# A change to a kernel

A Trainium2 kernel in Tile. Each change is traced through the code before it is run; then its result is given, and at the end why.

## The inputs

The reference program's inputs, by name, type and shape:

~~~text
x: float32 [128, 128, 2048]
itok_B_0_15: int32 [128]
itok_B_8_3872: int32 [128]
L0_cond_weights: float32 [16, 128, 128]
L1_cond_log_dt: float32 [128]
L1_cond_C: float32 [128, 64, 2]
L1_cond_log_A_real: float32 [128, 64]
L1_cond_A_imag: float32 [128, 64]
L1_cond_D: float32 [128]
~~~

## The kernel

This version passes the check below.

~~~python
import math
from contextlib import ExitStack, nullcontext
import concourse.bass as bass
import concourse.tile as tile
from concourse import mybir
from concourse.masks import make_identity
F32 = mybir.dt.float32
FR = mybir.dt.float32r
I32 = mybir.dt.int32
U8 = mybir.dt.uint8
AF = mybir.ActivationFunctionType
ALU = mybir.AluOpType
PSUM = bass.MemoryType.PSUM
DRAM = bass.MemoryType.DRAM
P = 128
NB = 128
T = 2048
SEGS = (4, 4)
NSEG = len(SEGS)
HG = 8
NPIECE = 16
NREP = 32
FILL = (3, 3)
PRIO = 200
PACE = 4
GEN1 = 5
PINS = "av"
SWAP = [k ^ 1 for k in range(32)]
NST = 64
SEG0 = [2 * P * sum(SEGS[:k]) for k in range(NSEG)]
MAGIC = 12582912.0
LOG2E = 1.4426950408889634
LN2_HI = 0.693359375
LN2_LO = -2.12194440e-4
def _inv2pi():
    v = 1.0 / (2.0 * math.pi)
    c1 = math.floor(v * 2**14) / 2**14
    c2 = math.floor((v - c1) * 2**26) / 2**26
    return c1, c2, v - c1 - c2
C1, C2, C3 = _inv2pi()
def _body(ctx, tc, x, cond, lens, w0, log_dt, cmat, log_ar, a_im, dvec, out):
    nc = tc.nc
    H = P
    const = ctx.enter_context(tc.tile_pool(name="const", bufs=1))
    dram = ctx.enter_context(tc.tile_pool(name="dram", bufs=1, space=DRAM))
    ps_y = ctx.enter_context(tc.tile_pool(name="ps_y", bufs=1, space=PSUM))
    ps_u = ctx.enter_context(tc.tile_pool(name="ps_u", bufs=2, space=PSUM))
    ps_a = ctx.enter_context(tc.tile_pool(name="ps_a", bufs=4, space=PSUM))
    xin_pool = ctx.enter_context(tc.tile_pool(name="xin", bufs=3))
    wb_pool = ctx.enter_context(tc.tile_pool(name="wb", bufs=4))
    xt_d = [dram.tile([H, P, n, P], F32, name=f"xt{s}") for s, n in enumerate(2 * m for m in SEGS)]
    kp_d = dram.tile([H, 383], F32, name="kp_d")
    rep_d = [dram.tile([NREP, HG, 383], F32, name=f"rep{g}") for g in range(H // HG)]
    tab_d = dram.tile([H // HG, P, 6, HG * 16], F32, name="tab_d")
    car_d = [dram.tile([H, P, NB], F32, name=f"car{s}") for s in range(NSEG - 1)]
    ident = const.tile([P, P], F32, name="ident")
    make_identity(nc, ident)
    lr = const.tile([P, H], F32, name="lr")
    li = const.tile([P, H], F32, name="li")
    mask = [const.tile([P, 2, m, NB], U8, name=f"mask{s}") for s, m in enumerate(SEGS)]
    gidx = const.tile([1, NB], I32, name="gidx")
    wsb = const.tile([P, 16, P], F32, name="wsb")
    def bcast(src, n):
        return bass.AP(tensor=src.tensor, offset=src.offset, ap=[[0, P], [1, n]])
    pinned = [False]
    picks = []
    def pin(ins):
        return tc.keep_in_program_order(ins) if pinned[0] else ins
    def dma(*args):
        return pin(nc.sync.dma_start(*args))
    def mm(*args, **kw):
        return pin(nc.tensor.matmul(*args, **kw))
    def tr(*args):
        return pin(nc.tensor.transpose(*args))
    def acopy(*args):
        return pina(nc.scalar.copy(*args))
    def vec(op, *args):
        return pinv(getattr(nc.vector, op)(*args))
    def pina(ins):
        return tc.keep_in_program_order(ins) if pinned[0] and "a" in PINS else ins
    def pinv(ins):
        return tc.keep_in_program_order(ins) if pinned[0] and "v" in PINS else ins
    class First:
        def __init__(self, s, pools):
            self.s, self.pools = s, pools
            self.nch = 2 * SEGS[s]
            self.bs = P // self.nch
            self.ng = NB // self.bs
            self.banks = self.nch // 4
            self.xb = 8 // self.nch
            self.n = NB * self.banks
            self.at = 0
            self.fetched = 0
            self.xi, self.wb = {}, {}
            self.stage = None
        def fetch(self):
            s, b0 = self.s, self.fetched * self.xb
            if b0 >= NB:
                return
            assert self.fetched <= (self.at // self.banks) // self.xb + 2
            self.fetched += 1
            ts = self.nch * P
            xi = xin_pool.tile([P, self.xb, ts], F32, tag="xi", name=f"xi{s}_{b0}")
            dma(xi, x[b0 : b0 + self.xb, :, SEG0[s] : SEG0[s] + ts].rearrange("b c t -> c b t"))
            for k in range(self.xb):
                b = b0 + k
                wb = wb_pool.tile([P, P], F32, tag="wb", name=f"wb{s}_{b}")
                with tc.issue_after(picks[-4].ins) if len(picks) >= 4 else nullcontext():
                    at = nc.gpsimd.value_load(gidx[0:1, b : b + 1], min_val=0, max_val=15 * P)
                    picks.append(
                        pin(nc.gpsimd.tensor_copy(wb, wsb.rearrange("p k d -> p (k d)")[:, bass.ds(at, P)]))
                    )
                self.xi[b], self.wb[b] = xi[:, k], wb
        def unit(self, ahead=2):
            b, half = divmod(self.at, self.banks)
            g, bi = divmod(b, self.bs)
            if bi == 0 and half == 0:
                self.stage = self.pools[g % len(self.pools)].tile([P, H, self.nch, self.bs], F32, tag="stage", name=f"stage{self.s}_{g}")
            while self.fetched <= b // self.xb + ahead and self.fetched * self.xb < NB:
                self.fetch()
            ps = ps_a.tile([P, 4, P], F32, tag="aux", name=f"l0_{self.s}_{b}_{half}")
            for k in range(4):
                c = half * 4 + k
                mm(ps[:, k, :], self.xi[b][:, c * P : (c + 1) * P], self.wb[b], start=True, stop=True)
            acopy(self.stage[:, :, half * 4 : half * 4 + 4, bi].rearrange("p d c -> p c d"), ps)
            self.at += 1
            if bi == self.bs - 1 and half == self.banks - 1:
                stores.extend((self.s, g, self.stage, k) for k in range(NPIECE))
    stores = []
    def store():
        if stores:
            s, g, stage, k = stores.pop(0)
            q = H // NPIECE
            hs = slice(k * q, (k + 1) * q)
            dma(
                xt_d[s][hs, :, g, :].rearrange("h t n -> t h n"),
                stage[:, hs].rearrange("p h c b -> p h (c b)"),
            )
    def prep(pool, tabp):
        v = nc.vector
        def small(name, w=NST, dt=F32, tag=None):
            return pool.tile([P, w], dt, tag=tag or name, name=name)
        nc.sync.dma_start(wsb, w0.rearrange("k c d -> c k d"))
        v.tensor_tensor(wsb, wsb, ident[:, None, :].to_broadcast([P, 16, P]), ALU.add)
        nc.sync.dma_start(gidx, cond.rearrange("(o b) -> o b", o=1))
        v.tensor_scalar(gidx, gidx, P, None, ALU.mult)
        yield
        lni = small("ci2", NB, I32)
        nc.sync.dma_start(lni, bcast(lens, NB))
        lnf = small("lnf", NB)
        v.tensor_copy(lnf, lni)
        ti = small("ti", T // P, I32)
        nc.gpsimd.iota(ti, [[P, T // P]], base=0, channel_multiplier=1)
        tf = small("tf", T // P)
        v.tensor_copy(tf, ti)
        for s in range(NSEG):
            for c in range(2 * SEGS[s]):
                k = SEG0[s] // P + c
                v.tensor_scalar(mask[s][:, c % 2, c // 2, :], lnf, tf[:, k : k + 1], None, ALU.is_gt)
        yield
        ldt = small("ldt", 1)
        nc.sync.dma_start(ldt, log_dt.rearrange("(h o) -> h o", o=1))
        cc = small("cc", 2 * NST)
        nc.sync.dma_start(cc, cmat.rearrange("h n r -> h (n r)"))
        la = small("la")
        nc.sync.dma_start(la, log_ar)
        ai = small("ai")
        nc.sync.dma_start(ai, a_im)
        def exp_parts(xv, w, tag):
            n, r, u = (pool.tile([P, 16 * NST], F32, tag="b4", bufs=6, name=f"e{k}_{tag}")[:, :w] for k in range(3))
            v.tensor_scalar(r, xv, -87.0, 88.0, ALU.max, ALU.min)
            v.tensor_scalar(n, r, LOG2E, MAGIC, ALU.mult, ALU.add)
            v.tensor_scalar(n, n, -MAGIC, None, ALU.add)
            v.scalar_tensor_tensor(r, n, -LN2_HI, r, ALU.mult, ALU.add)
            v.scalar_tensor_tensor(r, n, -LN2_LO, r, ALU.mult, ALU.add)
            v.tensor_scalar(u, r, 1.0 / 5040, None, ALU.mult)
            for k in (720, 120, 24, 6, 2):
                v.scalar_tensor_tensor(u, u, 1.0 / k, r, ALU.add, ALU.mult)
            v.scalar_tensor_tensor(r, u, 1.0, r, ALU.add, ALU.mult)
            sc = pool.tile([P, 16 * NST], I32, tag="b4", bufs=6, name=f"i_{tag}")
            v.tensor_scalar(sc[:, :w], n, 127.0, 8388608.0, ALU.add, ALU.mult)
            return r, sc[:, :w].bitcast(F32)
        def rnd(dst, src, grid=1.0):
            v.tensor_scalar(dst, src, MAGIC * grid, None, ALU.add)
            v.tensor_scalar(dst, dst, -MAGIC * grid, None, ALU.add)
        dt = small("dt", 1)
        p_, s_ = exp_parts(ldt, 1, "dt")
        v.scalar_tensor_tensor(dt, p_, 1.0, s_, ALU.add, ALU.mult)
        ea = small("ea")
        p_, s_ = exp_parts(la, NST, "la")
        v.scalar_tensor_tensor(ea, p_, 1.0, s_, ALU.add, ALU.mult)
        re = small("re")
        v.tensor_scalar(re, ea, dt[:, 0:1], -1.0, ALU.mult, ALU.mult)
        th = small("th")
        v.tensor_scalar(th, ai, dt[:, 0:1], None, ALU.mult)
        yield
        th1r = small("th1", NST, FR)
        v.tensor_copy(th1r, th)
        th1 = th1r.bitcast(F32)
        th2 = small("th2")
        v.tensor_sub(th2, th, th1)
        a0 = small("a0")
        a1 = small("a1")
        a2 = small("a2")
        fhi = small("fhi")
        flo = small("flo")
        v.tensor_scalar(a0, th1, C1, None, ALU.mult)
        rnd(a1, a0)
        v.tensor_sub(a0, a0, a1)
        v.tensor_scalar(a1, th2, C1, None, ALU.mult)
        v.scalar_tensor_tensor(a1, th1, C2, a1, ALU.mult, ALU.add)
        v.tensor_scalar(a2, th2, C2, None, ALU.mult)
        v.scalar_tensor_tensor(a2, th, C3, a2, ALU.mult, ALU.add)
        v.tensor_add(fhi, a0, a1)
        rnd(fhi, fhi, 2.0**-12)
        v.tensor_sub(a0, a0, fhi)
        v.tensor_add(a0, a0, a1)
        v.tensor_add(flo, a0, a2)
        yield
        NP9 = 9 * NST
        ang = pool.tile([P, 2, NP9], F32, tag="ang", name="ang")
        g = ang[:, 0, :]
        q = ang[:, 1, :]
        for k in range(9):
            v.tensor_scalar(g[:, k * NST : (k + 1) * NST], fhi, float(2**k), None, ALU.mult)
        rnd(q, g)
        v.tensor_sub(g, g, q)
        for k in range(9):
            gk = g[:, k * NST : (k + 1) * NST]
            v.scalar_tensor_tensor(gk, flo, float(2**k), gk, ALU.mult, ALU.add)
        rnd(q, g)
        v.tensor_sub(g, g, q)
        v.tensor_scalar(q, g, 0.25, None, ALU.add)
        tmp = pool.tile([P, 16 * NST], F32, tag="b4", bufs=6, name="tmp9")[:, :NP9]
        rnd(tmp, q)
        v.tensor_sub(q, q, tmp)
        v.tensor_scalar(ang, ang, 2.0 * math.pi, None, ALU.mult)
        v.tensor_scalar(ang, ang, -3.1415925, 3.1415925, ALU.max, ALU.min)
        yield
        sh = small("sh")
        nc.scalar.activation(sh, g[:, :NST], AF.Sin, scale=0.5)
        nc.scalar.activation(ang, ang, AF.Sin)
        sn, cs = g, q
        rem = pool.tile([P, 16 * NST], F32, tag="b4", bufs=6, name="rem")[:, :NP9]
        for k in range(9):
            v.tensor_scalar(rem[:, k * NST : (k + 1) * NST], re, float(2**k), None, ALU.mult)
        p_, s_ = exp_parts(rem, NP9, "mag")
        er = small("er")
        v.tensor_scalar(a0, s_[:, :NST], -1.0, None, ALU.add)
        v.tensor_mul(a1, p_[:, :NST], s_[:, :NST])
        v.tensor_add(a0, a0, a1)
        v.tensor_mul(a0, a0, cs[:, :NST])
        v.tensor_mul(a1, sh, sh)
        v.scalar_tensor_tensor(er, a1, -2.0, a0, ALU.mult, ALU.add)
        v.scalar_tensor_tensor(rem, p_, 1.0, s_, ALU.add, ALU.mult)
        v.tensor_mul(sn, sn, rem)
        v.tensor_mul(cs, cs, rem)
        yield
        def pw(k):
            return cs[:, k * NST : (k + 1) * NST], sn[:, k * NST : (k + 1) * NST]
        ccv = cc.rearrange("p (n r) -> p n r", r=2)
        c0, c1 = ccv[:, :, 0], ccv[:, :, 1]
        ei = pw(0)[1]
        nr, ni, csr, csi, cpr = (
            small(n, tag=t) for n, t in (("nr", "th"), ("ni", "th2"), ("csr", "flo"), ("csi", "la"), ("cpr", "re"))
        )
        cpi = small("cpi")
        v.tensor_mul(nr, c0, er)
        v.tensor_mul(a0, c1, ei)
        v.tensor_sub(nr, nr, a0)
        v.tensor_mul(ni, c0, ei)
        v.tensor_mul(a0, c1, er)
        v.tensor_add(ni, ni, a0)
        den = small("den", tag="fhi")
        v.tensor_mul(den, ea, ea)
        v.tensor_mul(a0, ai, ai)
        v.tensor_add(den, den, a0)
        v.tensor_mul(csr, ni, ai)
        v.tensor_mul(a0, nr, ea)
        v.tensor_sub(csr, csr, a0)
        v.tensor_mul(csi, ni, ea)
        v.tensor_mul(a0, nr, ai)
        v.tensor_add(csi, csi, a0)
        v.tensor_scalar(csi, csi, -1.0, None, ALU.mult)
        v.reciprocal(a1, den)
        v.tensor_mul(csr, csr, a1)
        v.tensor_mul(csi, csi, a1)
        yield
        def cmul(o_r, o_i, x_r, x_i, y_r, y_i, t):
            v.tensor_mul(o_r, x_r, y_r)
            v.tensor_mul(t, x_i, y_i)
            v.tensor_sub(o_r, o_r, t)
            v.tensor_mul(o_i, x_r, y_i)
            v.tensor_mul(t, x_i, y_r)
            v.tensor_add(o_i, o_i, t)
        l1r, l1i = pw(0)
        cmul(cpr, cpi, csr, csi, l1r, l1i, a0)
        gr, gi, hr, hi, zr, zi = (pool.tile([P, 16, NST], F32, tag="b4", bufs=6, name=f"pw{k}") for k in range(6))
        def scratch():
            return pool.tile([P, 8, NST], F32, tag="t2", name="ctmp")
        def cmul16(o, x, y):
            y = [a[:, None, :].to_broadcast([P, 8, NST]) for a in y]
            ctmp = scratch()
            for k in range(2):
                c = slice(8 * k, 8 * k + 8)
                cmul(o[0][:, c], o[1][:, c], x[0][:, c], x[1][:, c], *y, ctmp)
        def powers(o_r, o_i, k0):
            ctmp = scratch()
            v.memset(o_r[:, 0, :], 1.0)
            v.memset(o_i[:, 0, :], 0.0)
            b_r, b_i = pw(k0)
            v.tensor_copy(o_r[:, 1, :], b_r)
            v.tensor_copy(o_i[:, 1, :], b_i)
            for lev in range(1, 4):
                n = 2**lev
                b_r, b_i = (a[:, None, :].to_broadcast([P, n, NST]) for a in pw(k0 + lev))
                cmul(o_r[:, n : 2 * n, :], o_i[:, n : 2 * n, :], o_r[:, :n, :], o_i[:, :n, :],
                     b_r, b_i, ctmp[:, :n, :])
        powers(gr, gi, 0)
        yield
        powers(hr, hi, 4)
        yield
        def emit_table(idx, rows, name):
            tab = tabp.tile([P, H, 16], F32, tag="tab", name=f"tab_{name}")
            for qd in range(4):
                asm = pool.tile([P, 4, NST, 2], F32, tag="t2", name=f"asm_{name}_{qd}")
                for r, (src, f) in enumerate(rows):
                    v.tensor_scalar(asm[:, :, :, r], src[:, qd * 4 : qd * 4 + 4, :], f, None, ALU.mult)
                pt = ps_y.tile([P, 4, H], F32, tag=f"y{qd % 2}", name=f"pt_{name}_{qd}")
                for k in range(4):
                    nc.tensor.transpose(pt[:, k, :], asm[:, k].rearrange("p n r -> p (n r)"), ident)
                nc.scalar.copy(tab[:, :, qd * 4 : qd * 4 + 4].rearrange("p h k -> p k h"), pt)
                yield tab
            if idx is not None:
                nc.sync.dma_start(
                    tab_d[:, :, idx, :].rearrange("g p n -> p g n"),
                    tab.rearrange("p (g h) k -> p g (h k)", h=HG),
                )
        def run_table(holder, *args):
            for tab in emit_table(*args):
                holder[0] = tab
                yield
        hold = [None]
        yield from run_table(hold, 4, ((hr, 2.0), (hi, -2.0)), "a1c")
        a1c = hold[0]
        cmul16((zr, zi), (gr, gi), (csr, csi))
        yield
        yield from run_table(hold, None, ((zr, 1.0), (zi, 1.0)), "cg")
        cg = hold[0]
        zt = pool.tile([P, 127], F32, tag="zt", name="zt")
        v.memset(zt, 0.0)
        nc.sync.dma_start(kp_d[:, 0:127], zt)
        d1 = pool.tile([1, H], F32, tag="d1", name="d1")
        nc.sync.dma_start(d1, dvec.rearrange("(o h) -> o h", o=1))
        v.tensor_scalar(d1, d1, 1.0, None, ALU.add)
        for q4 in range(4):
            kp = ps_u.tile([16, 32, 16], F32, tag="u", name=f"kp{q4}")
            hq = slice(q4 * 32, q4 * 32 + 32)
            for k in range(32):
                h = q4 * 32 + k
                nc.tensor.matmul(kp[:, k, :], a1c[:, h, :], cg[:, h, :], start=True, stop=True)
            ksb = pool.tile([16, 32, 16], F32, tag="t2", name=f"ksb{q4}")
            nc.scalar.copy(ksb, kp)
            v.tensor_add(ksb[0:1, :, 0], ksb[0:1, :, 0], d1[:, hq])
            nc.sync.dma_start(kp_d[hq, 127:383].rearrange("h (i j) -> i h j", j=16), ksb)
            yield
        cmul16((zr, zi), (hr, hi), (cpr, cpi))
        yield
        yield from run_table(hold, 0, ((gr, 1.0), (gr, 1.0)), "gr")
        yield from run_table(hold, 1, ((gi, 1.0), (gi, 1.0)), "gi")
        yield from run_table(hold, 2, ((zr, 1.0), (zi, 1.0)), "a1b")
        yield from run_table(hold, 3, ((zi, -1.0), (zr, 1.0)), "a2b")
        yield from run_table(hold, 5, ((hi, -2.0), (hr, -2.0)), "a2c")
        asm = pool.tile([P, 4, NST, 2], F32, tag="t2", name="asm_l")
        b_r, b_i = pw(8)
        for r in range(2):
            v.tensor_copy(asm[:, 0, :, r], b_r)
            v.tensor_scalar(asm[:, 1, :, r], b_i, 2.0 * r - 1.0, None, ALU.mult)
        pt = ps_y.tile([P, 4, H], F32, tag="y0", name="pt_l")
        for k in range(2):
            nc.tensor.transpose(pt[:, k, :], asm[:, k].rearrange("p n r -> p (n r)"), ident)
        nc.scalar.copy(lr, pt[:, 0, :])
        nc.scalar.copy(li, pt[:, 1, :])
        yield
    stage_pool = ctx.enter_context(tc.tile_pool(name="stage", bufs=1))
    with ExitStack() as st:
        stage_pool0 = st.enter_context(tc.tile_pool(name="stage0", bufs=1))
        prep_pool = st.enter_context(tc.tile_pool(name="prep", bufs=1))
        tab_pool = st.enter_context(tc.tile_pool(name="tabp", bufs=2))
        gen = prep(prep_pool, tab_pool)
        next(gen)
        first = First(0, (stage_pool0, stage_pool))
        done = False
        for k in range(first.n):
            first.unit()
            store()
            if k % PACE == 0 and not done and next(gen, 0) == 0:
                done = True
        for _ in gen:
            pass
        for _ in range(2):
            store()
    with ExitStack() as st:
        xs_pool = st.enter_context(tc.tile_pool(name="xs", bufs=3))
        s_pool = st.enter_context(tc.tile_pool(name="st", bufs=2))
        xr_pool = st.enter_context(tc.tile_pool(name="xr", bufs=3))
        o_pool = st.enter_context(tc.tile_pool(name="o", bufs=2))
        w_pool = st.enter_context(tc.tile_pool(name="wts", bufs=2))
        g_pool = st.enter_context(tc.tile_pool(name="gen", bufs=1))
        units = [(s, h) for s in range(NSEG) for h in range(H)]
        U = {}
        def w_load(s, h0):
            if s == 0 and h0 % HG == 0:
                dma(
                    rep_d[h0 // HG],
                    bass.AP(tensor=kp_d[0:1, 0:1].tensor, offset=kp_d[h0 : h0 + 1, 0:1].offset,
                            ap=[[0, NREP], [383, HG], [1, 383]]),
                )
            if h0 % HG == 0:
                tabs = w_pool.tile([P, 6, HG, 16], F32, tag="tabs", name=f"tabs{s}_{h0}")
                dma(tabs.rearrange("p a h k -> p a (h k)"), tab_d[h0 // HG])
                U["tabs"] = tabs
            traw = g_pool.tile([P, 2, 256], F32, tag="traw", bufs=2, name=f"traw{s}_{h0}")
            for q in range(0, P, NREP):
                r0 = rep_d[h0 // HG][0:1, h0 % HG : h0 % HG + 1, 127 - q : 128 - q]
                dma(
                    traw[q : q + NREP],
                    bass.AP(tensor=r0.tensor, offset=r0.offset, ap=[[HG * 383 - 1, NREP], [383, 2], [1, 256]]),
                )
            U[(s, h0, "l")] = (U["tabs"], traw)
        def w_gen(s, h0):
            tabs, traw = U[(s, h0, "l")]
            k0 = h0 % HG
            tmp = g_pool.tile([P, 2, 16, 16], F32, tag="gtmp", name=f"gtmp{s}_{h0}")
            d3 = [P, 16, 16]
            made = []
            for a1, a2, rev, name in ((2, 3, True, "bt"), (4, 5, False, "cr")):
                o = g_pool.tile([P, 2, 16, 16], F32, tag=name, name=f"{name}{s}_{h0}")
                made.append(o)
                if name == "cr":
                    U[(s, h0, "g")] = (traw, *made)
                for k in range(2):
                    x1, x2, g1, g2 = (tabs[:, i, k0 + k, :] for i in (a1, a2, 0, 1))
                    if rev:
                        x1, x2, g1, g2 = (a[:, ::-1] for a in (x1, x2, g1, g2))
                    i1, i2 = (a[:, :, None].to_broadcast(d3) for a in (x1, x2))
                    j1, j2 = (a[:, None, :].to_broadcast(d3) for a in (g1, g2))
                    yield pin(nc.gpsimd.tensor_tensor(o[:, k], i1, j1, ALU.mult))
                    yield pin(nc.gpsimd.tensor_tensor(tmp[:, k], i2, j2, ALU.mult))
                yield pin(nc.gpsimd.tensor_tensor(o, o, tmp, ALU.add))
        gens = []
        def gen_some(k):
            while gens and k > 0:
                if next(gens[0], None) is None:
                    gens.pop(0)
                else:
                    k -= 1
        def w_parts(s, h0, name, shape, src):
            hi = w_pool.tile(shape, FR, tag=name + "h", name=f"{name}h{s}_{h0}")
            acopy(hi, src)
            lo = w_pool.tile(shape, FR, tag=name + "l", name=f"{name}l{s}_{h0}")
            for k in range(2):
                w = U.setdefault((s, h0 + k, "w"), {})
                w[name + "h"], w[name + "l"] = hi[:, k], lo[:, k]
            return lambda: vec("tensor_sub", lo, src, hi.bitcast(F32))
        def w_split_b(s, h0):
            bt = U[(s, h0, "g")][1]
            pb = ps_a.tile([P, 2, 2, P], F32, tag="aux", name=f"pb{s}_{h0}")
            for k in range(2):
                for half in range(2):
                    tr(pb[:, k, half, :], bt[:, k, half * 8 : half * 8 + 8, :].rearrange("p i j -> p (i j)"), ident)
            los.append(w_parts(s, h0, "b", [P, 2, 2, P], pb))
        def w_split_tc(s, h0):
            traw, bt, cr = U.pop((s, h0, "g"))
            U.pop((s, h0, "l"))
            los.append(w_parts(s, h0, "t", [P, 2, 256], traw))
            los.append(w_parts(s, h0, "c", [P, 2, 256], cr.rearrange("p h i j -> p h (i j)")))
        los = []
        def w_split_lo():
            if los:
                return los.pop(0)()
        def load(u):
            s, h = u
            nch = 2 * SEGS[s]
            xr = xr_pool.tile([P, nch, P], F32, tag="xr", name=f"xr{s}_{h}")
            dma(xr, xt_d[s][h])
            U[(*u, "xr")] = xr
        def carry_load(u):
            s, h = u
            sr = s_pool.tile([P, SEGS[s], NB], F32, tag="sr", bufs=3, name=f"sr{s}_{h}")
            if s > 0:
                dma(sr[:, 0, :], car_d[s - 1][h])
            U[(*u, "sr")] = sr
        def split_x(u):
            s, h = u
            m = SEGS[s]
            bs = P // (2 * m)
            xr = U.pop((*u, "xr")).rearrange("p g (c r b) -> p g c r b", r=2, b=bs)
            xp = xs_pool.tile([P, 2, m, NB], F32, tag="xp", bufs=4, name=f"xp{s}_{h}")
            for r in range(2):
                acopy(
                    xp[:, r].rearrange("p c (g b) -> p c g b", b=bs),
                    xr[:, :, :, r, :].rearrange("p g c b -> p c g b"),
                )
            U[(*u, "x")] = xp
        def split_h(u):
            s, h = u
            xp = U[(*u, "x")]
            xh = xs_pool.tile([P, 2, SEGS[s] * NB], FR, tag="xh", name=f"xh{s}_{h}")
            for r in range(2):
                acopy(xh[:, r], xp[:, r].rearrange("p c b -> p (c b)"))
            U[(*u, "x")] = (xp, xh)
        def split_lo(u):
            s, h = u
            xp, xh = U[(*u, "x")]
            xl = xs_pool.tile([P, 2, SEGS[s] * NB], FR, tag="xl", name=f"xl{s}_{h}")
            U[(*u, "x")] = (xp, xh, xl)
            for r in range(2):
                yield vec("tensor_sub", xl[:, r], xp[:, r].rearrange("p c b -> p (c b)"), xh[:, r].bitcast(F32))
        def bmm(u):
            w = U[(*u, "w")]
            xp, xh, xl = U[(*u, "x")]
            pu = ps_u.tile([P, SEGS[u[0]], NB], F32, tag="u", name=f"u{u[0]}_{u[1]}")
            puf = pu.rearrange("p c b -> p (c b)")
            ops = [(w["bh"], xh), (w["bh"], xl), (w["bl"], xh)]
            k = 0
            for r in range(2):
                for a, b in ops:
                    mm(puf, a[:, r, :], b[:, r, :], start=k == 0, stop=k == 5, skip_group_check=True)
                    k += 1
            U[(*u, "u")] = pu
        def chain(u, k, fill=lambda: None):
            s, h = u
            last = k == SEGS[s] - 1
            if k >= SEGS[s] or (last and s == NSEG - 1):
                return
            pu, sr = U[(*u, "u")], U[(*u, "sr")]
            dst = sr[:, k + 1, :] if not last else s_pool.tile([P, NB], F32, tag="co", bufs=3, name=f"co{s}_{h}")
            if s == 0 and k == 0:
                acopy(dst, pu[:, k, :])
            else:
                sw = s_pool.tile([P, NB], F32, tag="sw", name=f"sw{s}_{h}_{k}")
                vec("stream_shuffle", sw, sr[:, k, :], SWAP)
                vec("scalar_tensor_tensor", dst, sr[:, k, :], lr[:, h : h + 1], pu[:, k, :], ALU.mult, ALU.add)
                fill()
                vec("scalar_tensor_tensor", dst, sw, li[:, h : h + 1], dst, ALU.mult, ALU.add)
                fill()
            if last:
                U[(*u, "co")] = dst
        def carry_store(u):
            s, h = u
            co = U.pop((*u, "co"), None)
            if co is not None:
                dma(car_d[s][h], co)
        def ssplit(u):
            s, h = u
            m = SEGS[s]
            sr = U[(*u, "sr")]
            k0 = 1 if s == 0 else 0
            sh = s_pool.tile([P, m, NB], FR, tag="sh", name=f"sh{s}_{h}")
            sl = s_pool.tile([P, m, NB], FR, tag="sl", name=f"sl{s}_{h}")
            acopy(sh[:, k0:], sr[:, k0:])
            pin(nc.gpsimd.tensor_sub(sl[:, k0:], sr[:, k0:], sh[:, k0:].bitcast(F32)))
            U[(*u, "s")] = (sh, sl, k0)
        def tmm(u, part):
            w = U[(*u, "w")]
            xp, xh, xl = U[(*u, "x")]
            if part == 0:
                U[(*u, "y")] = tuple(
                    ps_y.tile([P, SEGS[u[0]], NB], F32, tag=f"y{r}", name=f"y{r}_{u[0]}_{u[1]}") for r in range(2)
                )
            dst, c, r, start = ((0, 0, 0, True), (1, 1, 0, True), (1, 0, 1, False))[part]
            d = U[(*u, "y")][dst].rearrange("p c b -> p (c b)")
            for k, (a, b) in enumerate(((w["th"], xh), (w["th"], xl), (w["tl"], xh))):
                mm(d, a[:, c * P : (c + 1) * P], b[:, r, :], start=start and k == 0, stop=False, skip_group_check=True)
        def cmm(u, par):
            w = U[(*u, "w")]
            sh, sl, k0 = U[(*u, "s")]
            d = U[(*u, "y")][par][:, k0:].rearrange("p c b -> p (c b)")
            for k, (a, b) in enumerate(((w["ch"], sh), (w["ch"], sl), (w["cl"], sh))):
                mm(d, a[:, par * P : (par + 1) * P], b[:, k0:].rearrange("p c b -> p (c b)"),
                   start=False, stop=k == 2, skip_group_check=True)
        def merge(u, par):
            xp = U[(*u, "x")][0]
            vec("copy_predicated", xp[:, par], mask[u[0]][:, par], U[(*u, "y")][par])
        def outz(u, part):
            s, h = u
            nch = 2 * SEGS[s]
            if part >= nch // 2:
                return
            xp = U[(*u, "x")][0]
            if part == 0:
                U[(*u, "o")] = o_pool.tile([P, nch, P], F32, tag="o", name=f"o{s}_{h}")
            if part % 2 == 0:
                U[(*u, "z")] = ps_a.tile([P, 4, P], F32, tag="aux", name=f"z{s}_{h}_{part}")
            o, z = U[(*u, "o")], U[(*u, "z")]
            for k in range(2):
                c = 2 * part + k
                tr(z[:, c % 4, :], xp[:, c % 2, c // 2, :], ident)
            if part % 2 == 1:
                acopy(o[:, part * 2 - 2 : part * 2 + 2, :], z)
        def out_store(u):
            s, h = u
            o = U[(*u, "o")]
            dma(out[:, h, SEG0[s] : SEG0[s] + 2 * P * SEGS[s]], o.rearrange("p c t -> p (c t)"))
            for key in ("w", "x", "u", "sr", "s", "y", "o", "z"):
                U.pop((*u, key), None)
        n = len(units)
        def at(i, f, *args):
            if 0 <= i < n:
                f(units[i], *args)
        def pair(i, f):
            if 0 <= i < n and units[i][1] % 2 == 0:
                f(*units[i])
        pinned[0] = True
        for i in (0, 2):
            pair(i, w_load)
        gens.append(w_gen(0, 0))
        gen_some(99)
        for i in range(4):
            at(i, load)
        for i in range(3):
            at(i, carry_load)
            at(i, split_x)
            at(i, split_h)
        for i in range(2):
            for _ in split_lo(units[i]):
                pass
        pair(0, w_split_b)
        pair(0, w_split_tc)
        for _ in range(3):
            w_split_lo()
        pair(4, w_load)
        gens.append(w_gen(0, 2))
        gen_some(99)
        at(0, bmm)
        for k in range(4):
            at(0, chain, k)
        at(0, ssplit)
        first = None
        for i, u in enumerate(units):
            s, h = u
            if h == 0 and s + 1 < NSEG:
                first = First(s + 1, (stage_pool,))
                period = (H - 8) // first.ng
            todo = 0
            if first is not None:
                g, ph = divmod(h, period)
                if g < first.ng:
                    nf = FILL[s]
                    np_ = period - nf
                    if ph < np_:
                        want = NPIECE - (NPIECE * (ph + 1)) // np_
                        while len(stores) > want:
                            store()
                        if ph == np_ - 1:
                            while first.fetched * first.xb < min(NB, first.at // first.banks + 3 * first.xb):
                                first.fetch()
                    else:
                        ph -= np_
                        todo = (32 * (ph + 1)) // nf - (32 * ph) // nf
                else:
                    store()
                    store()
            else:
                store()
                store()
            def l0(left):
                nonlocal todo
                want = (todo_all * left) // 7
                while todo > want:
                    first.unit()
                    todo -= 1
            todo_all = todo
            at(i + 4, load)
            at(i - 1, carry_store)
            at(i - 2, out_store)
            at(i + 3, carry_load)
            at(i - 1, merge, 1)
            at(i + 1, bmm)
            xlo = split_lo(units[i + 2]) if i + 2 < n else iter(())
            def lo_x():
                next(xlo, None)
            def steps(k, *between):
                todo = list(between)
                at(i + 1, chain, k, lambda: todo.pop(0)() if todo else None)
                while todo:
                    todo.pop(0)()
            l0(6)
            steps(0, *[w_split_lo] * (2 if h % 2 else 0))
            at(i, tmm, 0)
            at(i - 1, outz, 0)
            l0(5)
            pair(i + 2, w_split_b)
            pair(i + 4, lambda *u: gens.append(w_gen(*u)))
            gen_some(GEN1)
            steps(1, lo_x, *[w_split_lo] * (0 if h % 2 else 1))
            at(i, tmm, 1)
            at(i - 1, outz, 1)
            l0(4)
            pair(i + 2, w_split_tc)
            pair(i + 5, w_load)
            at(i, tmm, 2)
            at(i - 1, outz, 2)
            l0(3)
            at(i, cmm, 0)
            at(i - 1, outz, 3)
            if s == 0:
                steps(2, lo_x)
                steps(3, lambda: at(i, merge, 0))
            else:
                steps(2, lo_x, lambda: at(i, merge, 0))
                steps(3)
            at(i + 3, split_x)
            at(i + 1, ssplit)
            at(i + 3, split_h)
            l0(2)
            at(i, cmm, 1)
            gen_some(5 - GEN1)
            l0(1)
            l0(0)
            if h == H - 1 and first is not None:
                assert first.at == first.n
                first = None
        at(n - 1, merge, 1)
        for part in range(4):
            at(n - 1, outz, part)
        at(n - 2, out_store)
        at(n - 1, out_store)
_INS = ["x", "itok_B_0_15", "itok_B_8_3872", "L0_cond_weights", "L1_cond_log_dt", "L1_cond_C",
        "L1_cond_log_A_real", "L1_cond_A_imag", "L1_cond_D"]
def kernel(**inputs):
    import numpy as np
    import concourse.bacc as bacc
    from concourse.bass_utils import run_bass_kernel_spmd
    nc = bacc.Bacc("TRN2", target_bir_lowering=False, num_devices=1)
    arrays, args = {}, []
    for name in _INS:
        a = np.ascontiguousarray(inputs[name])
        arrays[f"in_{name}"] = a
        args.append(nc.dram_tensor(f"in_{name}", a.shape, mybir.dt.from_np(a.dtype), kind="ExternalInput").ap())
    args.append(nc.dram_tensor("out_0", (NB, P, T), F32, kind="ExternalOutput").ap())
    with ExitStack() as es:
        tc = es.enter_context(tile.TileContext(nc))
        with ExitStack() as ctx:
            _body(ctx, tc, *args)
    r = run_bass_kernel_spmd(nc, [arrays], core_ids=[0])
    return r.results[0]["out_0"]
~~~

## The check

Each version is built for the chip and then run in the instruction-level simulator with its race detector on. The run must end, and the outputs must be finite and agree with the reference within bounds. A version can fail by a data race, a semaphore race, a deadlock, NaN or inf, wrong values, a read of memory that it has not written, or a refusal by the build. The simulator fills memory that was never written with NaN and refuses most reads of bytes that still belong to an earlier tile. Tile gives a tile its slot at its first write; tiles of one tag take their slots in the order in which the code first writes them, while other ready work may be reordered; a deadlock over slots is found when the kernel is built. The race detector takes semaphore waits and drains, with what follows from them, as order. Queue order serves between TensorE's matmuls and transposes, except in the row-tile case below; on another engine it does not order a compute instruction's write after an earlier compute instruction's read, whatever the distance. It also counts as data races, when nothing orders them, two engines on one PSUM bank and 32-partition quadrant, reads included; two matmuls from different row tiles of one tiling mode into one bank and quadrant; and two Pool instructions in which different Q7 cores both read or both write the same 16 partitions, the cores being counted from each operand's start partition. A wait on an engine's compute instruction covers its earlier compute instructions. Most reads of SBUF or PSUM bytes last written under another tensor's name are refused, padding included.

## Change 1, to the kernel above

~~~diff
--- before.py
+++ after.py
@@ -23,6 +23,7 @@
 FILL = (3, 3)
 PRIO = 200
 PACE = 4
+AHEAD = (3, 4)
 GEN1 = 5
 PINS = "av"
 SWAP = [k ^ 1 for k in range(32)]
@@ -46,8 +47,7 @@
     ps_y = ctx.enter_context(tc.tile_pool(name="ps_y", bufs=1, space=PSUM))
     ps_u = ctx.enter_context(tc.tile_pool(name="ps_u", bufs=2, space=PSUM))
     ps_a = ctx.enter_context(tc.tile_pool(name="ps_a", bufs=4, space=PSUM))
-    xin_pool = ctx.enter_context(tc.tile_pool(name="xin", bufs=3))
-    wb_pool = ctx.enter_context(tc.tile_pool(name="wb", bufs=4))
+    wb_pool = ctx.enter_context(tc.tile_pool(name="wb", bufs=6))
     xt_d = [dram.tile([H, P, n, P], F32, name=f"xt{s}") for s, n in enumerate(2 * m for m in SEGS)]
     kp_d = dram.tile([H, 383], F32, name="kp_d")
     rep_d = [dram.tile([NREP, HG, 383], F32, name=f"rep{g}") for g in range(H // HG)]
@@ -64,8 +64,13 @@
         return bass.AP(tensor=src.tensor, offset=src.offset, ap=[[0, P], [1, n]])
     pinned = [False]
     picks = []
+    pooled = []
     def pin(ins):
         return tc.keep_in_program_order(ins) if pinned[0] else ins
+    def gps(op, *args):
+        ins = pin(getattr(nc.gpsimd, op)(*args))
+        pooled.append(ins)
+        return ins
     def dma(*args):
         return pin(nc.sync.dma_start(*args))
     def mm(*args, **kw):
@@ -81,8 +86,8 @@
     def pinv(ins):
         return tc.keep_in_program_order(ins) if pinned[0] and "v" in PINS else ins
     class First:
-        def __init__(self, s, pools):
-            self.s, self.pools = s, pools
+        def __init__(self, s, xin_pool, ahead, pools):
+            self.s, self.xin_pool, self.ahead, self.pools = s, xin_pool, ahead, pools
             self.nch = 2 * SEGS[s]
             self.bs = P // self.nch
             self.ng = NB // self.bs
@@ -97,26 +102,27 @@
             s, b0 = self.s, self.fetched * self.xb
             if b0 >= NB:
                 return
-            assert self.fetched <= (self.at // self.banks) // self.xb + 2
+            assert self.room()
             self.fetched += 1
             ts = self.nch * P
-            xi = xin_pool.tile([P, self.xb, ts], F32, tag="xi", name=f"xi{s}_{b0}")
+            xi = self.xin_pool.tile([P, self.xb, ts], F32, tag="xi", name=f"xi{s}_{b0}")
             dma(xi, x[b0 : b0 + self.xb, :, SEG0[s] : SEG0[s] + ts].rearrange("b c t -> c b t"))
             for k in range(self.xb):
                 b = b0 + k
                 wb = wb_pool.tile([P, P], F32, tag="wb", name=f"wb{s}_{b}")
-                with tc.issue_after(picks[-4].ins) if len(picks) >= 4 else nullcontext():
+                back = pooled[-1:] if pinned[0] else picks[-4:-3]
+                with tc.issue_after(back[0].ins) if back else nullcontext():
                     at = nc.gpsimd.value_load(gidx[0:1, b : b + 1], min_val=0, max_val=15 * P)
-                    picks.append(
-                        pin(nc.gpsimd.tensor_copy(wb, wsb.rearrange("p k d -> p (k d)")[:, bass.ds(at, P)]))
-                    )
+                    picks.append(gps("tensor_copy", wb, wsb.rearrange("p k d -> p (k d)")[:, bass.ds(at, P)]))
                 self.xi[b], self.wb[b] = xi[:, k], wb
-        def unit(self, ahead=2):
+        def room(self):
+            return self.fetched <= (self.at // self.banks) // self.xb + self.ahead - 1
+        def unit(self):
             b, half = divmod(self.at, self.banks)
             g, bi = divmod(b, self.bs)
             if bi == 0 and half == 0:
                 self.stage = self.pools[g % len(self.pools)].tile([P, H, self.nch, self.bs], F32, tag="stage", name=f"stage{self.s}_{g}")
-            while self.fetched <= b // self.xb + ahead and self.fetched * self.xb < NB:
+            while self.fetched <= b // self.xb + self.ahead - 1 and self.fetched * self.xb < NB:
                 self.fetch()
             ps = ps_a.tile([P, 4, P], F32, tag="aux", name=f"l0_{self.s}_{b}_{half}")
             for k in range(4):
@@ -140,10 +146,12 @@
         v = nc.vector
         def small(name, w=NST, dt=F32, tag=None):
             return pool.tile([P, w], dt, tag=tag or name, name=name)
-        nc.sync.dma_start(wsb, w0.rearrange("k c d -> c k d"))
-        v.tensor_tensor(wsb, wsb, ident[:, None, :].to_broadcast([P, 16, P]), ALU.add)
         nc.sync.dma_start(gidx, cond.rearrange("(o b) -> o b", o=1))
+        for k in (slice(0, 8), slice(8, 16)):
+            nc.sync.dma_start(wsb[:, k], w0[k].rearrange("k c d -> c k d"))
         v.tensor_scalar(gidx, gidx, P, None, ALU.mult)
+        for k in (slice(0, 8), slice(8, 16)):
+            v.tensor_tensor(wsb[:, k], wsb[:, k], ident[:, None, :].to_broadcast([P, 8, P]), ALU.add)
         yield
         lni = small("ci2", NB, I32)
         nc.sync.dma_start(lni, bcast(lens, NB))
@@ -347,7 +355,7 @@
         yield
         yield from run_table(hold, None, ((zr, 1.0), (zi, 1.0)), "cg")
         cg = hold[0]
-        zt = pool.tile([P, 127], F32, tag="zt", name="zt")
+        zt = pool.tile([P, 127], F32, tag="t2", name="zt")
         v.memset(zt, 0.0)
         nc.sync.dma_start(kp_d[:, 0:127], zt)
         d1 = pool.tile([1, H], F32, tag="d1", name="d1")
@@ -385,28 +393,30 @@
     stage_pool = ctx.enter_context(tc.tile_pool(name="stage", bufs=1))
     with ExitStack() as st:
         stage_pool0 = st.enter_context(tc.tile_pool(name="stage0", bufs=1))
+        xin_pool = st.enter_context(tc.tile_pool(name="xin", bufs=AHEAD[0]))
         prep_pool = st.enter_context(tc.tile_pool(name="prep", bufs=1))
         tab_pool = st.enter_context(tc.tile_pool(name="tabp", bufs=2))
         gen = prep(prep_pool, tab_pool)
         next(gen)
-        first = First(0, (stage_pool0, stage_pool))
+        first = First(0, xin_pool, AHEAD[0], (stage_pool0, stage_pool))
         done = False
         for k in range(first.n):
             first.unit()
-            store()
+            if k % 2:
+                store()
             if k % PACE == 0 and not done and next(gen, 0) == 0:
                 done = True
         for _ in gen:
             pass
-        for _ in range(2):
-            store()
+        store()
     with ExitStack() as st:
         xs_pool = st.enter_context(tc.tile_pool(name="xs", bufs=3))
         s_pool = st.enter_context(tc.tile_pool(name="st", bufs=2))
-        xr_pool = st.enter_context(tc.tile_pool(name="xr", bufs=3))
+        xr_pool = st.enter_context(tc.tile_pool(name="xr", bufs=2))
         o_pool = st.enter_context(tc.tile_pool(name="o", bufs=2))
         w_pool = st.enter_context(tc.tile_pool(name="wts", bufs=2))
         g_pool = st.enter_context(tc.tile_pool(name="gen", bufs=1))
+        xin_pool = st.enter_context(tc.tile_pool(name="xinb", bufs=AHEAD[1]))
         units = [(s, h) for s in range(NSEG) for h in range(H)]
         U = {}
         def w_load(s, h0):
@@ -445,9 +455,9 @@
                         x1, x2, g1, g2 = (a[:, ::-1] for a in (x1, x2, g1, g2))
                     i1, i2 = (a[:, :, None].to_broadcast(d3) for a in (x1, x2))
                     j1, j2 = (a[:, None, :].to_broadcast(d3) for a in (g1, g2))
-                    yield pin(nc.gpsimd.tensor_tensor(o[:, k], i1, j1, ALU.mult))
-                    yield pin(nc.gpsimd.tensor_tensor(tmp[:, k], i2, j2, ALU.mult))
-                yield pin(nc.gpsimd.tensor_tensor(o, o, tmp, ALU.add))
+                    yield gps("tensor_tensor", o[:, k], i1, j1, ALU.mult)
+                    yield gps("tensor_tensor", tmp[:, k], i2, j2, ALU.mult)
+                yield gps("tensor_tensor", o, o, tmp, ALU.add)
         gens = []
         def gen_some(k):
             while gens and k > 0:
@@ -560,7 +570,7 @@
             sh = s_pool.tile([P, m, NB], FR, tag="sh", name=f"sh{s}_{h}")
             sl = s_pool.tile([P, m, NB], FR, tag="sl", name=f"sl{s}_{h}")
             acopy(sh[:, k0:], sr[:, k0:])
-            pin(nc.gpsimd.tensor_sub(sl[:, k0:], sr[:, k0:], sh[:, k0:].bitcast(F32)))
+            gps("tensor_sub", sl[:, k0:], sr[:, k0:], sh[:, k0:].bitcast(F32))
             U[(*u, "s")] = (sh, sl, k0)
         def tmm(u, part):
             w = U[(*u, "w")]
@@ -619,29 +629,32 @@
         gen_some(99)
         for i in range(4):
             at(i, load)
+        pair(0, w_split_b)
+        pair(0, w_split_tc)
         for i in range(3):
             at(i, carry_load)
             at(i, split_x)
             at(i, split_h)
-        for i in range(2):
-            for _ in split_lo(units[i]):
-                pass
-        pair(0, w_split_b)
-        pair(0, w_split_tc)
-        for _ in range(3):
-            w_split_lo()
+            if i < 2:
+                for _ in split_lo(units[i]):
+                    pass
+            if i == 0:
+                for _ in range(3):
+                    w_split_lo()
         pair(4, w_load)
         gens.append(w_gen(0, 2))
         gen_some(99)
         at(0, bmm)
-        for k in range(4):
+        for k in range(3):
             at(0, chain, k)
         at(0, ssplit)
+        at(1, bmm)
+        at(1, chain, 0)
         first = None
         for i, u in enumerate(units):
             s, h = u
             if h == 0 and s + 1 < NSEG:
-                first = First(s + 1, (stage_pool,))
+                first = First(s + 1, xin_pool, AHEAD[1], (stage_pool,))
                 period = (H - 8) // first.ng
             todo = 0
             if first is not None:
@@ -653,9 +666,8 @@
                         want = NPIECE - (NPIECE * (ph + 1)) // np_
                         while len(stores) > want:
                             store()
-                        if ph == np_ - 1:
-                            while first.fetched * first.xb < min(NB, first.at // first.banks + 3 * first.xb):
-                                first.fetch()
+                        if ph >= np_ - AHEAD[1] and first.room():
+                            first.fetch()
                     else:
                         ph -= np_
                         todo = (32 * (ph + 1)) // nf - (32 * ph) // nf
@@ -677,24 +689,28 @@
             at(i - 2, out_store)
             at(i + 3, carry_load)
             at(i - 1, merge, 1)
-            at(i + 1, bmm)
             xlo = split_lo(units[i + 2]) if i + 2 < n else iter(())
             def lo_x():
                 next(xlo, None)
-            def steps(k, *between):
+            def steps(j, k, *between):
                 todo = list(between)
-                at(i + 1, chain, k, lambda: todo.pop(0)() if todo else None)
+                at(j, chain, k, lambda: todo.pop(0)() if todo else None)
                 while todo:
                     todo.pop(0)()
             l0(6)
-            steps(0, *[w_split_lo] * (2 if h % 2 else 0))
+            los_now = [w_split_lo] * (2 if h % 2 else 0)
+            if s == 0:
+                steps(i, 3, *los_now)
+                los_now = []
+            if i + 1 < n and units[i + 1][0] > 0:
+                steps(i + 1, 0, *los_now)
             at(i, tmm, 0)
             at(i - 1, outz, 0)
             l0(5)
             pair(i + 2, w_split_b)
             pair(i + 4, lambda *u: gens.append(w_gen(*u)))
             gen_some(GEN1)
-            steps(1, lo_x, *[w_split_lo] * (0 if h % 2 else 1))
+            steps(i + 1, 1, lo_x, *[w_split_lo] * (0 if h % 2 else 1))
             at(i, tmm, 1)
             at(i - 1, outz, 1)
             l0(4)
@@ -705,20 +721,18 @@
             l0(3)
             at(i, cmm, 0)
             at(i - 1, outz, 3)
-            if s == 0:
-                steps(2, lo_x)
-                steps(3, lambda: at(i, merge, 0))
-            else:
-                steps(2, lo_x, lambda: at(i, merge, 0))
-                steps(3)
+            steps(i + 1, 2, lo_x, lambda: at(i, merge, 0))
             at(i + 3, split_x)
             at(i + 1, ssplit)
-            at(i + 3, split_h)
             l0(2)
             at(i, cmm, 1)
             gen_some(5 - GEN1)
             l0(1)
             l0(0)
+            at(i + 2, bmm)
+            if i + 2 < n and units[i + 2][0] == 0:
+                at(i + 2, chain, 0)
+            at(i + 3, split_h)
             if h == H - 1 and first is not None:
                 assert first.at == first.n
                 first = None
~~~

### Trace

1. Hunks.
- AHEAD, and `wb` at 6 slots; the global `xin` pool goes.
- `gps` records Pool instructions in `pooled`.
- `First` takes a pool and a depth; `fetch` gates `value_load` on `pooled[-1:]` when pinned; `room()`.
- `wsb` loaded and summed in two halves.
- `zt` moves to tag `t2`.
- `xin` in the first phase, `xinb` in the second; stores on odd units only, one afterwards instead of two.
- `xr` at 2 slots.
- Prologue reordered; chain step 3 of unit 0 left out, `bmm(1)` and `chain(1,0)` added.
- Loop: `bmm(i+2)` at the end, chain step 0 at the end for segment 0, step 3 deferred to iteration i, `merge(i,0)` and `split_h` moved.

2. Space, first phase, bytes per partition.
- const: 512·4 (ident, lr, li, gidx) + 2048 masks + 8192 wsb = 12288.
- wb 3072, stages 131072, xin 3·4096 = 12288, tabp 16384: running total 175104.
- prep: b4 24576, ang 4608, t2 2048, d1 512, ci2, lnf and cc 1536, ti and tf 128, ldt and dt 64 (32 each with padding), fifteen 256-byte tiles (la, ai, ea, re, th, th1, th2, a0, a1, a2, fhi, flo, sh, er, cpi) 3840: 37312.
- Sum 212416, against 208 KiB = 212992, which the Trainium skill's SBUF page gives as roughly the usable size. It fits by a few hundred bytes.

3. Space, second phase.
- const, wb, stage 80896; xs 16384 + 12288 + 12288 = 40960; st 6144 + 1024 + 1536 + 8192 = 16896; xr 8192; o 8192; wts 6144 + 24576 = 30720; gen 10240; xinb 16384.
- Sum 212480, so a few hundred bytes remain. The passing version peaked at 211904. Any further reservation by the builder is not visible; on the printed numbers it fits.

4. Does `zt` in `t2` collide? `t2` slots are 2048 bytes and `zt` needs 508. `memset` writes all 127 columns before the DMA reads them, and `ksb0` takes the slot after that DMA. No other `t2` tile is live across `zt`.

5. `wsb` halves: slices 0:8 and 8:16 cover all 16, and each add reads `ident` broadcast over 8. The first pick follows `next(gen)`, so both halves are traced before it.

6. Gating. With fewer than four picks, `picks[-4:-3]` is empty; with four it is element 0, as before. When pinned, `pooled` already holds the `w_gen` instructions. `.ins` was already taken from pinned returns through `picks`. Every edge points backwards.

7. Stores of the first phase. Group g ends at unit 32g+31, an odd one. Its 16 pieces go out at units 32g+31, 33, ..., 61. The same stage pool is rewritten from unit 32g+64. After unit 255 one piece of group 7 is out, and the single extra `store()` makes two, so 14 remain. Do the loads then read unwritten `xt_d`? Pieces 0 and 1 cover h 0..15. `want` is 15, 14, 12 at h = 0, 1, 2, so pieces 2 and 3 leave at h = 2, and want reaches 0 at h = 11. `load(i+4)` first needs piece 2 at i = 12. Covered, and the stage is free before the first L0 unit at ph = 12.

8. Second `First`: nch 8, xb 1, ng 8, period 15, np_ 12. Fetch f is allowed while f ≤ at//2 + 3, so the unit f−4 that used its `xinb` slot is already traced; `wb` needs only f−6. At unit b the fetches reach b+3, and `assert self.room()` holds. After a period fetched = 16g+3; ph ≥ 8 fetches once, then `room()` is false. At 128 `fetch` returns before the assert. Units per period are 32, so 8·32 = 256 = first.n. The segment-1 pieces of the last group go out at h = 120..127, two per iteration; `load(128)` at i = 124 needs piece 0, already stored.

9. `xr` with two slots. In the loop `load(i+4)` takes xr(i+2)'s slot, read by `split_x(i+2)` at iteration i−1. In the prologue loads 2 and 3 wait for `split_x(0)` and `split_x(1)`, traced later. Could ACT wait on them? Before `split_x(0)` it copies pb, traw and cr, which need only `w_load(0)` and `w_gen(0,0)`, both ahead of the loads. `w_load(4)`, behind the loads on SP, feeds nothing earlier. It resolves.

10. Prologue chain: steps 0..2 of unit 0 write sr[:,1..3], which is all that `ssplit(0)` reads with k0 = 1. Step 3 writes `co`, not `sr`, at iteration 0 through `steps(i, 3, ...)`; `carry_store(0)` comes at iteration 1. The three `w_split_lo` calls run before `bmm(0)` and `bmm(1)`.

11. `bmm(i+2)` at the end of iteration i: are xl and bl written? `lo_x` runs once in `steps(i+1, 1, ...)` and once in `steps(i+1, 2, ...)`, covering r = 0 and 1. For even h `w_split_b` appends the b closure and step 1 pops it; the t and c closures are popped at the next, odd, iteration, in `steps(i, 3)` for segment 0 or `steps(i+1, 0)` otherwise. At i = 127 the first takes them and `los_now = []`. At i = 255 nothing is left over. The `u` slot belongs to unit i, whose last reader `chain(i,3)` ran at the top of the iteration (for segment 1, step 2 ran at i−1).

12. Chain indices. Segment 0: step 0 of unit i+1 came at the end of i−1, steps 1 and 2 at i, then `ssplit(i+1)`. Segment 1: step 0 in iteration i, since `units[i + 1][0] > 0`; step 3 returns. Unit 127 gets step 0 at i = 125, unit 128 at i = 127. None is missed or repeated.

13. The suspicious place: `sr`, three slots, at the segment boundary. `carry_load` writes only in segment 1. Iteration 125: sr(128) is first written before sr(127); 125 and 126 are live, and 124's slot was freed by `chain(124,3)`. At its end sr(127) takes 125's slot, free after `chain(125,3)`. Iteration 126: sr(129) must wait for sr(126), whose last read, `chain(126,3)`, is traced after that DMA. Does DVE need anything behind the DMA on SP? `chain(126,3)` needs sr(126), pu(126), `co` (carry_store(123) was at 124) and `merge(125,1)` before it, all earlier. So the DMA waits and proceeds. Iteration 127 repeats this with sr(130). By iteration 128 sr(128) was fully read in 127. No cycle.

14. Remaining slots. xh(i+3) takes xh(i), last read by `tmm(i,2)`, earlier in the iteration. xp(i+3) takes xp(i−1), read by `outz(i-1,3)` before it. `merge(i,0)` follows `cmm(i,0)`, and `bmm` and `tmm` read xh and xl, not xp. cr's low part is popped before the odd iteration's Pool work rewrites cr. PSUM is 2+2+4 banks as before, and distinct tiles hold distinct banks.

15. The forecast is a pass. The riskiest new access is the write of sr(129) while sr(126) still awaits its last chain step; `steps(i, 3, *los_now)` closes it, as it depends on nothing behind that DMA. The leftover risk is the narrow space margin, then a slot deadlock at the boundary.

Verdict before the run: it passes the check (chance of passing: 80 in 100).

### Result

The version passed the check.

## Why change 1 passed

A near version read memory that it had not written, or went out of bounds:

~~~text
RuntimeError: Attempt to read data for sbuf tensor sr1_0_18751 (id: 2815) accessed memory that's potentially conflicting with
  - sr0_124_18387 (line 500, 
~~~

From that version to this one:

~~~diff
--- before.py
+++ after.py
@@ -702,5 +702,6 @@
             if s == 0:
                 steps(i, 3, *los_now)
-            else:
+                los_now = []
+            if i + 1 < n and units[i + 1][0] > 0:
                 steps(i + 1, 0, *los_now)
             at(i, tmm, 0)
~~~

The easiest place to break is the segment boundary, where chain step 0 changes its position. For segment 0 it is traced two units ahead, at the end of an iteration, under `if i + 2 < n and units[i + 2][0] == 0:`; for segment 1 it is traced one unit ahead. Unit 128 is refused by the first test at i = 126, so iteration 127, itself still segment 0, must issue it. `if i + 1 < n and units[i + 1][0] > 0:` does that by testing the next unit, and `chain` then writes `sr[:, 1, :]` of `sr1_0`.

The near version put that call in the `else` of `if s == 0:`. At i = 127 only `steps(i, 3, *los_now)` ran, so unit 128 had no step 0. `carry_load` had written only `sr[:, 0, :]`. First writes run 124, 125, 126, 128, 127, so with `bufs=3` `sr1_0` holds the former slot of `sr0_124`, the pair in the message. The reader is likely step 1's `stream_shuffle` of `sr[:, 1, :]`; the printed message does not name it. The deciding rule comes from the check and the message: most reads of bytes last written under another tensor's name are refused. The kernel before the change traced `chain(i+1, 0)` in every iteration. That segment 1 otherwise runs correctly without that step is not run.

On a chip. No chip run of this version is shown, and a pass in the simulator leaves that open.

The trace in hindsight. The forecast was right. Step 12 decided it: "unit 128 at i = 127", which is exactly the step that the near version lost. Step 15 ranked the `sr(129)` slot wait as riskiest; the near run broke one step away, in the same tag.

One slip: step 13 lists `merge(125,1)` among what is "all earlier". If that means earlier than the DMA, it is false, since iteration 126 traces `at(i + 3, carry_load)` before `at(i - 1, merge, 1)`; the merge's inputs were all traced by iteration 125 and it needs nothing behind the DMA, so no cycle follows.

The recounted sums, 212416, 212480 and 211904, hold. The pass settles the space margin and the boundary slot wait for this build. Step 3 left the builder's other reservations open.

To carry over. When a pipelined step moves to a different lead for one segment, list for the units on both sides of the boundary which iteration issues each step, and check that the guard tests the unit being issued rather than the current one.
